# A change to a kernel

A Trainium2 kernel in Tile. Each change is traced through the code before it is run; then its result is given, and at the end why.

## The inputs

The reference program's inputs, by name, type and shape:

~~~text
x: float32 [16, 112, 256]
ctx_1024: float32 [16, 375, 256]
mask_BxS2_bf1: bool [16, 375]
mask_1x1xSxS2_ik1: int32 [1, 1, 112, 375]
g_xattn: float32 [4]
g_ffn: float32 [4]
L0_xattn_wq: float32 [256, 256]
L0_xattn_bq: float32 [256]
L0_xattn_wk: float32 [256, 256]
L0_xattn_bk: float32 [256]
L0_xattn_wv: float32 [256, 256]
L0_xattn_bv: float32 [256]
L0_xattn_ln_g: float32 [256]
L0_xattn_ln_b: float32 [256]
L0_xattn_kan_base_w: float32 [256, 256]
L0_xattn_kan_spline_w: float32 [256, 256, 8]
L0_xattn_kan_spline_scaler: float32 [256, 256]
L0_ffn_Wq: float32 [256, 256]
L0_ffn_routers: float32 [255, 256]
L0_ffn_leaf_keys: float32 [256, 256]
L0_ffn_leaf_values: float32 [256, 256]
L0_ffn_Wout_w: float32 [256, 256]
L0_ffn_Wout_b: float32 [256]
L1_xattn_Wq: float32 [1024, 256]
L1_xattn_Wkv: float32 [2048, 256]
L1_xattn_Wout: float32 [256, 1024]
L1_xattn_b_out: float32 [256]
L1_ffn_w1: float32 [8, 256, 128]
L1_ffn_b1: float32 [8, 128]
L1_ffn_w2: float32 [8, 128, 256]
L1_ffn_b2: float32 [8, 256]
L1_ffn_centroids: float32 [8, 256]
L1_ffn_w_route: float32 [8, 256]
L2_xattn_Wq: float32 [256, 256]
L2_xattn_bq: float32 [256]
L2_xattn_Wk: float32 [256, 256]
L2_xattn_bk: float32 [256]
L2_xattn_Wv: float32 [256, 256]
L2_xattn_bv: float32 [256]
L2_xattn_Wo: float32 [256, 256]
L2_xattn_bo: float32 [256]
L2_ffn_ln_w: float32 [256]
L2_ffn_Wg: float32 [256, 8]
L2_ffn_bg: float32 [8]
L2_ffn_W1a: float32 [8, 256, 1024]
L2_ffn_b1a: float32 [8, 1024]
L2_ffn_W1b: float32 [8, 256, 1024]
L2_ffn_b1b: float32 [8, 1024]
L2_ffn_W2: float32 [8, 1024, 256]
L2_ffn_b2: float32 [8, 256]
L3_xattn_Wq: float32 [256, 256]
L3_xattn_bq: float32 [256]
L3_xattn_Wk: float32 [256, 256]
L3_xattn_bk: float32 [256]
L3_xattn_Wv: float32 [256, 256]
L3_xattn_bv: float32 [256]
L3_xattn_Wo: float32 [256, 256]
L3_xattn_bo: float32 [256]
L3_ffn_w1: float32 [8, 704, 256]
L3_ffn_w2: float32 [8, 256, 704]
L3_ffn_w3: float32 [8, 704, 256]
L3_ffn_new_w1: float32 [1, 704, 256]
L3_ffn_new_w2: float32 [1, 256, 704]
L3_ffn_new_w3: float32 [1, 704, 256]
L3_ffn_gate_weight: float32 [8, 256]
L3_ffn_new_gate_weight: float32 [1, 256]
L3_ffn_gate_bias: float32 [1]
~~~

## The kernel

This version passes the check below. Parts that the changes do not touch are left out, as marked.

~~~python
from contextlib import ExitStack
import numpy as np
import concourse.bacc as bacc
import concourse.bass as bass
import concourse.tile as tile
from concourse import mybir
from concourse._compat import with_exitstack
from concourse.bass_utils import run_bass_kernel_spmd
from concourse.masks import make_identity, make_upper_triangular
F32 = mybir.dt.float32
U8 = mybir.dt.uint8
BF16 = mybir.dt.bfloat16
# ... lines 13 to 15 left out
AX = mybir.AxisListType
PSUM = bass.MemoryType.PSUM
P = 128
NB, S, KV, D = 16, 112, 375, 256
KC = 125
T = NB * S
NT = T // P
HT = NT // 2
GT = 4 * S
LN_EPS = 1e-5
MASKED = 2.0 ** 50
FMAX = 3.4028234663852886e38
FEPS = 1.1920928955078125e-07
E1, E2, E3 = 8, 8, 9
# ... lines 30 to 38 stand in the diff
    at = 0
    for name, n in [
        ("bq0", 2), ("bk0", 2), ("lng", 2), ("lnb", 2), ("b1", 8),
        ("bqA", 4), ("bqB", 4), ("bkC", 4), ("lnw", 2), ("b1a", 64), ("b1b", 64),
        ("bqP", 4), ("bk3", 2), ("wroute", 16), ("wg", 16), ("wgate", 18),
    ]:
        _COLS[name] = (at, n)
        at += n
    return at
NCOL = _col_layout()
_ROWS = {}
def _row_layout():
    at = 0
    for name, n in [
# ... lines 53 to 60 left out
C_CEN = 744
NCON = 752
@with_exitstack
def flamingo_kernel(ctx, tc, a, out):
    nc = tc.nc
    const = ctx.enter_context(tc.tile_pool(name="const", bufs=1))
    wpool = ctx.enter_context(tc.tile_pool(name="wpool", bufs=6))
# ... lines 68 to 71 left out
    def banks(tag):
        return tc.tile_pool(name=f"{tag}ps", bufs=2, space=PSUM)
    def wslot(name):
        return wpool.tile([P, 2048], F32, tag="w", name=name)
    def load_w(name, src=None):
        t = wslot(name)
        src = a[name] if src is None else src
# ... lines 79 to 89 left out
    x = const.tile([P, NT, D], F32, name="x")
# ... lines 91 to 93 left out
    rows = const.tile([P, NROW], F32, name="rows")
    nc.scalar.dma_start(rows, a["rows"].partition_broadcast(P))
    cols = const.tile([P, NCOL], F32, name="cols")
# ... lines 97 to 99 left out
    con = const.tile([P, NCON], F32, name="con")
    nc.sync.dma_start(con, a["con"])
    e_rows = const.tile([8, 3, D], F32, name="e_rows")
    nc.sync.dma_start(e_rows, a["e_rows"])
    hT = const.tile([P, 2, T], F32, name="hT")
    ident = const.tile([P, P], F32, name="ident")
    make_identity(nc, ident)
    ident_b = const.tile([P, P], BF16, name="ident_b")
    nc.vector.tensor_copy(ident_b, ident)
    def col(name, i=0):
        at, n = _COLS[name]
        return cols[:, at + i:at + i + 1]
    def cmat(name, k, n):
        at, _ = _COLS[name]
        return cols[:, at + k * n:at + (k + 1) * n]
    def row(name, parts=P):
        at, n = _ROWS[name]
        return rows[:parts, at:at + n]
    b2x = const.tile([P, 2, 2], F32, name="b2x")
# ... lines 119 to 127 left out
    mvs = const.tile([P, NT, 2], F32, name="mvs")
    rss = const.tile([P, NT], F32, name="rss")
    gt = const.tile([P, 8], F32, name="gt")
# ... lines 131 to 139 left out
    def inv_sqrt_parts(dst, src, eps, op=ALU.add, pin=free, up=None):
        v = lnp.tile(list(src.shape), F32, tag=f"v{src.shape[1]}", name="v", bufs=2)
        t = lnp.tile(list(src.shape), F32, tag=f"t{src.shape[1]}", name="t", bufs=2)
        def guess():
            if up is None:
# ... lines 145 to 178 left out
    def scaled(n, pin=free, keep=None):
        h = lnp.tile([P, D], F32, tag="h", name=f"h{n}") if keep is None else keep[:, n, :]
        pin(nc.vector.tensor_scalar(
            h, x[:, n, :], mvs[:, n, 0:1], rss[:, n:n + 1], ALU.subtract, ALU.mult
        ))
        return h
    def norm_rows(n, bank, tr=None, act=True, scale_by=None, keep=None, h=None):
        pin = tc.keep_in_program_order if tr else free
        if h is None:
            h = scaled(n, pin, keep)
        tp = bank(f"tp{n}")
        if len(tp.shape) == 2:
            tp = tp[:, :D].rearrange("p (c t) -> p c t", c=2)
        for c in range(2):
            (tr or nc.tensor.transpose)(tp[:, c, :], h[:, c * P:(c + 1) * P], ident)
        if scale_by is not None:
            for c in range(2):
                nc.scalar.activation(
                    hT[:, c, n * P:(n + 1) * P], tp[:, c, :], AF.Identity,
                    scale=col(scale_by, c),
                )
            return
        dst, src = hT[:, :, n * P:(n + 1) * P], tp
# ... lines 202 to 206 left out
    def mm2(dst, lhs, rhs, mm=None):
        for k in range(2):
            (mm or nc.tensor.matmul)(dst, lhs(k), rhs(k), start=(k == 0), stop=(k == 1))
    def spin(dst, n, src=None, mm=None):
        for _ in range(n):
            (mm or nc.tensor.matmul)(
                dst, ident, rows[:, :dst.shape[1]] if src is None else src, start=True, stop=True
            )
    def gated_add(pool, n, ps, g, bias):
        src = ps
        if bias is not None:
            t = pool.tile([P, D], F32, tag="oadd", name=f"oadd{n}", bufs=2)
            nc.vector.tensor_tensor(t, ps, bias, ALU.add)
# ... lines 220 to 222 left out
    def context(pool, tag, b, bufs=2):
# ... lines 224 to 275 left out
    def gated_biases(pool, gates, which):
        gT = pool.tile([8, T], F32, tag="gT", name="gT", bufs=1)
        def turn(n0):
            m = min(4, NT - n0)
            tp = ps_mm(f"gtp{n0}")
            for i in range(m):
                nc.tensor.transpose(tp[:8, i * P:(i + 1) * P], gates[:, n0 + i, :], ident)
            nc.scalar.copy(gT[:, n0 * P:(n0 + m) * P], tp[:8, :m * P])
# ... lines 284 to 291 left out
    def attention8(pool, pp, tag, hd, nu, qb, wq, wk, wv, q_out, k_out, unit_done,
# ... lines 293 to 310 left out
        def kv_tasks(w):
# ... lines 312 to 322 left out
            def v_part(i, act):
                if i == 0:
                    made["v", w] = pool.tile([KC, 3, W], F32, tag="v", name=f"{tag}v{w}", bufs=3)
                ps = bank(f"vps{w}_{i}")
                both(ps[:KC, :W], lambda k: made["cb", b][:, k, i * KC:(i + 1) * KC],
                     lambda k: wv(k, un))
                copy(made["v", w][:, i, :], ps[:KC, :W], act)
            return [lambda act, c=c: k_part(c, act) for c in range(nc_)] + [
                lambda act, i=i: v_part(i, act) for i in range(3)]
        def q_tasks(G):
            n = qb * S
            def q_part(c, act):
# ... lines 335 to 338 left out
                ps = bank(f"qps{G}_{c}")
# ... lines 340 to 345 left out
        def scores(w, half):
            b, un = divmod(w, nu)
            if mask_of is not None and un == 0 and half == 0:
# ... lines 349 to 352 left out
            pe = pool.tile([S, 4, KV], F32, tag="pe", name=f"{tag}pe{w}_{half}", bufs=2)
            made["pe", w, half] = pe
            for p in range(2):
                sc = pp.tile([P, 2, 512], F32, tag="sc", name=f"{tag}sc{w}_{half}{p}", bufs=2)
# ... lines 357 to 361 left out
            for p in range(2):
                sc = made["sc", p]
                mx = pool.tile([S, 2], F32, tag="mx", name=f"{tag}mx{w}_{half}{p}", bufs=3)
                made["mx", p] = mx
                if mask_of is None:
                    pin(nc.vector.tensor_reduce(mx, sc[:S, :, :KV], AX.X, ALU.max, negate=True))
# ... lines 368 to 373 left out
        def exponentials(w, half, p):
            pe, sc, mx = made["pe", w, half], made["sc", p], made["mx", p]
            sums = made["sums", w][:, 4 * half + 2 * p:4 * half + 2 * p + 2]
            for j in range(2):
                e = pe[:, 2 * p + j, :]
                pin(nc.scalar.activation(
                    e, sc[:S, j, :KV] if mask_of is None else e, AF.Exp, bias=mx[:, j:j + 1],
                    scale=1.0 if mask_of is None else -1.0, accum_out=sums[:, j:j + 1],
# ... lines 382 to 389 left out
        def by_keys(w, half, p):
            pe = made["pe", w, half]
            if p == 0:
                made["pT", w, half] = pool.tile(
                    [KC, 4, 3 * S], F32, tag="pT", name=f"{tag}pT{w}_{half}", bufs=2
                )
            pT = made["pT", w, half]
            for h in (2 * p, 2 * p + 1):
                tp = bank(f"tp{w}_{half}{h}")
                for i in range(3):
                    tr(tp[:KC, i * S:(i + 1) * S], pe[:, h, i * KC:(i + 1) * KC], ident[:S, :S])
                copy(pT[:, h, :], tp[:KC, :3 * S], h in by_act)
# ... lines 402 to 419 left out
        for t in (first(bank, tr) if first else []) + q_tasks(0):
# ... lines 421 to 423 left out
        steps = [(w, half) for w in range(units) for half in range(2)]
        group = nu * qb
        for s in range(len(steps) + 1):
            if s < len(steps):
                w, half = steps[s]
# ... lines 429 to 440 left out
            if s < len(steps) and steps[s][1] == 0:
                n = (n + 1) // 2
            todo, late = late[:n], late[n:]
            now = steps[s] if s < len(steps) else None
            for p in range(2):
                if s >= 1:
                    by_keys(*steps[s - 1], p)
# ... lines 448 to 461 left out
            if calm:
                calm.pop(0)()
            if s >= 1:
                late += values(*steps[s - 1])
        for t in late:
            t(False)
    def to_slots(dst, src, second=nc.sync):
        for h in range(8):
            p0 = 32 * (h % 4)
            pin = free if second is nc.sync else pinned
            pin((second if h % 2 else nc.sync).dma_start(dst[p0:p0 + 16, h // 4::2, :], src[16 * h:16 * h + 16, :, :]))
    half_on = [(r // 16) * 16 + (r + 8) % 16 for r in range(32)]
    def rotary_parts(pool, tag, dst, src, cos, sin, sign, pin=free):
# ... lines 475 to 485 left out
    def kv_store(tag):
        k = dram.tile([NB, P, 2, KV], F32, name=f"{tag}ks")
        v = dram.tile([NB, KC, 3, 512], F32, name=f"{tag}vs")
# ... lines 489 to 491 left out
    NB3 = 6
    def keys_and_values3(pool, tag, batches, ahead=0):
        wkv = pool.tile([P, 1024], F32, name=f"{tag}w", bufs=1)
        nc.sync.dma_start(wkv, a["w_l3"][:, 1024:])
        wk, wv = (w3(wkv, i * 512, D) for i in range(2))
        at = _COLS["bk3"][0]
        return keys_and_values(
            pool, tag, lambda k, c: wk[:, k, c * P:(c + 1) * P], lambda k: wv[:, k, :],
            cols[:, at:at + 2], store_kv3, batches, ahead,
        )
    def fill(n=1):
        for _ in range(n):
            if filler:
# ... lines 505 to 511 stand in the diff
        store_queue = nc.scalar if ahead else nc.sync
        cbs = [context(pool, tag, b, ahead) for b in batches] if ahead else []
        def k_part(b, c):
            if c == 0:
                held["cb"] = cbs.pop(0) if ahead else context(pool, tag, b, 3)
                held["kc"] = pool.tile([P, 2, KV], F32, tag="kc", name=f"{tag}kc{b}", bufs=2)
            if fill_pairs:
                if c == 0:
                    held["kp"] = ps_pair(f"{tag}kps{b}")
                ps = held["kp"][:, c, :]
            else:
                ps = ps_pt(f"{tag}kps{b}_{c}")
            kc = held["kc"]
            mm2(ps[:, :KV], lambda k: wk(k, c), lambda k: held["cb"][:, k, :])
            nc.scalar.activation(kc[:, c, :], ps[:, :KV], AF.Identity, bias=bk[:, c:c + 1])
            if c == 1:
                store_queue.dma_start(ks[b], kc)
        def v_part(b, i0, n):
            if fill_pairs:
                if i0 == 0:
                    held["vp"] = ps_pair(f"{tag}vps{b}")
                ps = held["vp"][:, i0 // 2, :]
            else:
                ps = (ps_o if n == 2 else ps_mm)(f"{tag}vps{b}_{i0}")
# ... lines 536 to 542 stand in the diff
            )
            if i0:
                store_queue.dma_start(vs[b], vt.rearrange("p i h e -> p i (h e)"))
        todo = []
        for b in batches:
            todo += [lambda b=b: k_part(b, 0), lambda b=b: k_part(b, 1),
                     lambda b=b: v_part(b, 0, 2), lambda b=b: v_part(b, 2, 1)]
        return todo
    empty = const.tile([P, D], F32, name="empty")
    nc.vector.memset(empty, 0.0)
    def query_slots(pool, tag):
        return pool.tile([P, 4, T], F32, name=f"{tag}qT", bufs=1)
    def zero_slots(qT, G):
        pinned(nc.vector.memset(qT[:, :, G * GT:(G + 1) * GT], 0.0))
    def k_tiles(pool, tag):
        return [pool.tile([P, 4, KV], F32, name=f"{tag}kT{i}", bufs=1) for i in range(3)]
    def v_tiles(pool, tag):
        return [pool.tile([KC, 3, 512], F32, name=f"{tag}v{i}", bufs=1) for i in range(3)]
# ... lines 561 to 569 left out
    def query_group(pool, tag, qT, wq, q_out, G, ps=None, mm=None, later=None):
        qc = pool.tile([P, 2, GT], F32, tag="qc", name=f"{tag}qc{G}", bufs=2)
        if ps is None:
            ps = ps_pair(f"{tag}qps{G}")
        for c in range(2):
            mm2(ps[:, c, :GT], lambda k: wq(k, c), lambda k: hT[:, k, G * GT:(G + 1) * GT], mm)
# ... lines 576 to 578 left out
        if later is None:
# ... lines 580 to 583 left out
    def moments_at(*at):
        return lambda *_: moments(*at, pinned)
    def roots_at(*at):
        return lambda *_: roots(*at, pinned)
    hs = {}
    def scaled_at(n):
        return lambda *_: hs.update({n + i: scaled(n + i, pinned) for i in range(2)})
    def rows_at(n, m=2, scale_by=None):
        def task(room, three, mm, tr):
            ps = room()
            for i in range(m):
                norm_rows(n + i, lambda _: ps[:, 2 * i:2 * i + 2, :], tr, scale_by=scale_by,
                          h=hs.pop(n + i))
        return task
    both = const.tile([P, NT, 16], F32, name="both")
    class Outcome:
        def __init__(self, wo, g, rms, scale_by, w, E, bias, store, with_x):
            self.wo, self.g, self.rms, self.scale_by = wo, g, rms, scale_by
            self.w, self.E, self.bias, self.store, self.with_x = w, E, bias, store, with_x
        def add(self, n, ps, mm=None, pin=free):
            for i in range(2):
                for c in range(2):
                    mm2(ps[:, 2 * i + c, :], lambda k: hT[:, k, (n + i) * P:(n + i + 1) * P],
# ... lines 607 to 614 left out
        def route(self, n, ps, mm=None, pin=free):
# ... lines 616 to 622 left out
            pin(nc.vector.tensor_tensor(
                both[:, n:n + 2, :E], ps[:, :32].rearrange("p (i e) -> p i e", i=2)[:, :, :E],
                self.bias.unsqueeze(1).to_broadcast([P, 2, E]), ALU.add,
            ))
        def tasks(self, at, to, behind, bias):
            for n, at_n in zip(range(0, NT - 2, 2), at):
# ... lines 629 to 631 left out
                todo = [bias[n // 2], moments_at(n, 1), moments_at(n + 1, 1)]
                todo += [lambda n=n, i=i: self.part(n, i, pinned) for i in range(4)]
                todo += [lambda n=n + i: self.scale(n, pinned) for i in range(2)]
                for i, t in enumerate(todo):
                    s = add_at + 1 + min(i, 7)
                    behind.setdefault(min(s, 64 + i // 3), []).append(t)
                for i, s in enumerate(rows):
                    m = 2 // len(rows)
                    to.setdefault(s, []).append(rows_at(n + i, m, self.scale_by))
# ... lines 641 to 646 left out
        def rest(self, tag, bias):
# ... lines 648 to 650 left out
            bias[n // 2]()
            moments(n, 2)
            roots(n, 2, rms=self.rms)
            for i in range(n, n + 2):
                self.scale(i)
                norm_rows(i, ps_pt, scale_by=self.scale_by, h=hs.pop(i))
            self.route(n, ps_o(f"{tag}r"))
    def attention16(pool, pp, tag, qT, kTs, vs_, store, nm=None, maskT=None, tasks=({}, {}, {}), spins=(0, 0)):
        units = 4 * NB
        between, amid, behind = tasks
# ... lines 661 to 669 left out
        tiles = {}
# ... lines 671 to 676 left out
        def scores(u):
# ... lines 678 to 686 left out
            if nm is None:
                pinned(nc.vector.tensor_reduce(mx[:, :, 16], sc[:S, :, :KV], AX.X, ALU.min))
            else:
                for j in range(4):
                    ms = pool.tile([S, KV], F32, tag="ms", name=f"{tag}ms{u}_{j}", bufs=2)
# ... lines 692 to 696 left out
        def queries_above(u):
            b, gr = divmod(u, 4)
            qa = pool.tile([P, S], F32, tag="qa", name=f"{tag}qa{u}", bufs=3)
            nc.vector.tensor_tensor(
                qa, mi[:, M_MX:M_MX + S], qT[:, gr, cols_of(b)], ALU.subtract
            )
            tiles["qa", u] = qa
        def by_keys(r):
# ... lines 705 to 707 left out
            if maskT is not None:
                for i in range(n):
                    mm(st[:KC, i, :3 * S], ident_b[:KC, :KC], maskT, start=True, stop=False)
            for c in range(3):
                for i, h in enumerate(heads):
                    kT, qa, p0 = kTs[h // 16 % 3], tiles["qa", h // 4], 32 * (h % 4)
                    mm(st[:KC, i, c * S:(c + 1) * S],
                       kT[p0:p0 + 32, h // 4 % 4, c * KC:(c + 1) * KC], qa[p0:p0 + 32, :],
                       start=maskT is None, stop=maskT is None or c == 2)
            pT = pool.tile([KC, 3, 3 * S], F32, tag="pT", name=f"{tag}pT{r}", bufs=4)
            nc.scalar.activation(pT[:, :n, :], st[:KC, :n, :3 * S], AF.Exp)
# ... lines 719 to 732 left out
        def normalise(u):
# ... lines 734 to 739 left out
            nc.vector.tensor_tensor(
                o.rearrange("p (h e) -> p h e", h=4), p3[:, :, :16],
                sums.unsqueeze(2).to_broadcast([S, 4, 16]), ALU.mult,
# ... lines 743 to 755 left out
        for s in range(units + 6):
# ... lines 757 to 759 left out
            def three():
                return pp.tile([P, 3, 512], F32, tag="sT", name=f"{tag}bt{s}_{len(tiles)}", bufs=1)
            def free_bank():
                if "free" not in tiles:
                    tiles["free"] = pp.tile([P, 4, 512], F32, tag="sS", name=f"{tag}fr", bufs=1)
                    tiles["next"] = 0
                tiles["next"] += 1
                return tiles["free"][:, tiles["next"] % 4, :].rearrange("p (c t) -> p c t", c=4)
# ... lines 768 to 799 left out
            for t in behind.get(s, ()):
# ... lines 801 to 807 left out
    def outcome_bias(pool, tag, wo, bv_at, bias, g):
        bvc = pool.tile([P, 2], F32, name=f"{tag}bvc", bufs=1)
        nc.sync.dma_start(bvc, a["rows"][bv_at:bv_at + D].rearrange("(c p) -> p c", p=P))
        ps = ps_mm(f"{tag}bias")
        mm2(ps[:, :D], lambda k: bvc[:, k:k + 1].to_broadcast([P, P]), lambda k: wo[:, k, :])
        brow = pool.tile([P, D], F32, name=f"{tag}brow", bufs=1)
        nc.vector.tensor_tensor(brow, ps[:, :D], row(bias), ALU.add)
        nc.vector.tensor_scalar(brow, brow, g, None, ALU.mult)
        def add(n0):
            m = min(2, NT - n0)
            xs = x[:, n0:n0 + m, :]
            pinned(nc.vector.tensor_tensor(
                xs, xs, brow.unsqueeze(1).to_broadcast([P, m, D]), ALU.add
            ))
        return [lambda n0=n0: add(n0) for n0 in range(0, NT, 2)]
    ones_b = const.tile([P, P], BF16, name="ones_b")
    nc.vector.memset(ones_b, 1.0)
    tri_b = const.tile([P, P], BF16, name="tri_b")
    make_upper_triangular(nc, tri_b, 1.0, diag=False)
    token_no = const.tile([P, NT], F32, name="token_no")
    nc.gpsimd.iota(
        token_no, [[P, NT]], base=0, channel_multiplier=1, allow_small_or_imprecise_dtypes=True,
    )
    less_T = const.tile([P, NT], F32, name="less_T")
    nc.vector.tensor_scalar(less_T, token_no, float(T), None, ALU.subtract)
    count = const.tile([P, P], F32, name="count")
    nc.gpsimd.iota(
        count, [[1, P]], base=0, channel_multiplier=0, allow_small_or_imprecise_dtypes=True,
    )
    down = const.tile([P, E3], F32, name="down")
    nc.vector.tensor_scalar(down, count[:, :E3], -1.0, float(E3), ALU.mult, ALU.add)
# ... lines 839 to 846 stand in the diff
        nc.gpsimd.dma_start(rs[T:, :], empty)
# ... lines 848 to 855 stand in the diff
        nc.vector.tensor_copy(sel.rearrange("p e n -> p n e"), two)
        sel2 = sel.rearrange("p e n -> p (e n)")
        what = small([P, 2, 2 * NT], "what")
        prod = small([P, 2, NT, n_e], "prod")
        nc.vector.tensor_tensor(
            prod, one, gates.unsqueeze(1).to_broadcast([P, 2, NT, n_e]), ALU.mult
        )
        nc.vector.tensor_reduce(
            what[:, 1, :].rearrange("p (k n) -> p k n", k=2), prod, AX.X, ALU.add
        )
        cp, tp = ps_pt(f"{tag}cp"), ps_pt(f"{tag}tp")
        w = n_e * NT
        nc.tensor.matmul(cp[:, :w], tri_b, sel2, start=True, stop=True)
        nc.tensor.matmul(tp[:, :w], ones_b, sel2, start=True, stop=True)
        tot = small([P, n_e, NT], "tot")
        nc.scalar.copy(tot.rearrange("p e n -> p (e n)"), tp[:, :w])
        if not filler:
            spin(ps_o(f"{tag}spin")[:, :w], 30, tot.rearrange("p e n -> p (e n)"))
        upto = small([P, n_e, NT], "upto")
        nc.vector.tensor_tensor_scan(
# ... lines 876 to 904 stand in the diff
            ALU.mult,
        )
        nc.vector.tensor_reduce(pos, prod, AX.X, ALU.add)
        posi, lo_i, hi_i = (small([P, 2, NT], n, I32) for n in ("posi", "lo_i", "hi_i"))
        lo, hi = small([P, 2, NT], "lo"), small([P, 2, NT], "hi")
        nc.vector.tensor_copy(posi, pos)
        nc.vector.tensor_scalar(hi_i, posi, 7, None, ALU.logical_shift_right)
        nc.vector.tensor_copy(hi, hi_i)
        nc.vector.scalar_tensor_tensor(lo, hi, -float(P), pos, ALU.mult, ALU.add)
        at_hi = small([P, 2 * NT, nt], "at_hi")
        nc.vector.tensor_tensor(
            at_hi, hi.rearrange("p k n -> p (k n)").unsqueeze(2).to_broadcast([P, 2 * NT, nt]),
            count[:, :nt].unsqueeze(1).to_broadcast([P, 2 * NT, nt]), ALU.is_equal,
        )
        nc.vector.scalar_tensor_tensor(
            what[:, 0, :].rearrange("p (k n) -> p k n", k=2), lo, -1.0,
            less_T.unsqueeze(1).to_broadcast([P, 2, NT]), ALU.mult, ALU.add,
        )
        val = small([P, 2 * NT, 2, nt], "val")
        nc.vector.tensor_tensor(
            val, at_hi.unsqueeze(2).to_broadcast([P, 2 * NT, 2, nt]),
            what.rearrange("p j t -> p t j").unsqueeze(3).to_broadcast([P, 2 * NT, 2, nt]),
            ALU.mult,
        )
        at_lo = small([P, 2 * NT, P], "at_lo")
        for k in range(2):
            nc.vector.tensor_tensor(
                at_lo[:, k * NT:(k + 1) * NT, :], lo[:, k, :].unsqueeze(2).to_broadcast([P, NT, P]),
                count.unsqueeze(1).to_broadcast([P, NT, P]), ALU.is_equal,
            )
        ps = ps_mm(f"{tag}slot")
        for i in range(2 * NT):
            nc.tensor.matmul(
                ps[:, :2 * nt], at_lo[:, i, :], val[:, i].rearrange("p j s -> p (j s)"),
                start=(i == 0), stop=(i == 2 * NT - 1),
            )
        if filler:
            fill(len(filler))
# ... lines 943 to 957 stand in the diff
        )
        gs = small([P, nt], "gslot", F32, keep)
        nc.scalar.copy(gs, ps[:, nt:2 * nt])
        return ei, tok, gs
    def expert_blocks(
        pool, keep, tag, n_e, weights, chunks, biased, ei, tok, gs, dst, scale_by=None, hooks=None,
# ... lines 964 to 1049 stand in the diff
    with tc.tile_pool(name="yT", bufs=1) as yTp:
        yT = yTp.tile([P, 2, T], F32, name="yT")
        wq, wk, wv, wbase = (w3(w_l0, i * 512, D) for i in range(4))
        with tc.tile_pool(name="l0x", bufs=2) as pool:
            bqv = pool.tile([P, 2], F32, name="bqv", bufs=1)
            at = _ROWS["bv0"][0]
            nc.scalar.dma_start(bqv, a["rows"][at:at + D].rearrange("(c p) -> p c", p=P))
            nc.vector.tensor_tensor(
                bqv, bqv, cols[:, _COLS["bq0"][0]:_COLS["bq0"][0] + 2], ALU.add
            )
            res = {}
            ends = {0: 3, 4: 7, 8: 11, 12: 14, 15: 15}
            y = pool.tile([S, NB, D], F32, name="y", bufs=1)
            ready, calm, made0 = [], [], []
            ymv = pool.tile([S, NB, 2], F32, name="ymv", bufs=1)
            yrs = pool.tile([S, NB], F32, name="yrs", bufs=1)
            def q_out0(dst, ps, c, G, act):
                if c == 0:
                    res[G] = pool.tile([P, 2, GT], F32, tag="res", name=f"res{G}", bufs=2)
                tc.keep_in_program_order(
                    nc.scalar.activation(res[G][:, c, :], ps, AF.Identity, bias=bqv[:, c:c + 1])
                )
                return nc.vector.tensor_scalar(
                    dst, ps, col("bq0", c), 1.0 / 16.0, ALU.add, ALU.mult
                )
            def k_out0(dst, ps, c, act):
                if act:
                    return nc.scalar.activation(dst, ps, AF.Identity, bias=col("bk0", c))
                return nc.vector.tensor_scalar(dst, ps, col("bk0", c), None, ALU.add)
            def unit_done0(b, un, po, sums, bank, mm, tr):
# ... lines 1080 to 1083 left out
                def by_queries(act):
# ... lines 1085 to 1091 left out
                    pin(nc.vector.tensor_tensor(
                        y[:, b, :].rearrange("p (h e) -> p h e", h=8),
                        ps[:S, :D].rearrange("p (h e) -> p h e", h=8),
                        sums.unsqueeze(2).to_broadcast([S, 8, 32]), ALU.mult,
# ... lines 1096 to 1098 left out
                    for f, last in ends.items():
                        if last == b:
# ... lines 1101 to 1112 left out
            def rows_of_y(b0, b1):
                for b in range(b0, b1):
                    tc.keep_in_program_order(nc.vector.tensor_scalar(
                        y[:, b, :], y[:, b, :], ymv[:, b, 0:1], yrs[:, b:b + 1],
                        ALU.subtract, ALU.mult,
                    ))
                    ready.append(lambda act, b=b: turned_y(b))
            def turned_y(b):
                bank, tr = made0
                tp = bank(f"ytp{b}")
                for c in range(2):
                    tr(tp[:, c * S:(c + 1) * S], y[:, b, c * P:(c + 1) * P], ident[:S, :S])
                for c in range(2):
                    tc.keep_in_program_order(nc.vector.tensor_scalar(
                        yT[:, c, b * S:(b + 1) * S], tp[:, c * S:(c + 1) * S],
                        col("lng", c), col("lnb", c), ALU.mult, ALU.add,
# ... lines 1129 to 1131 left out
            behind = [(4, 5, 6), (7, 8), (9, 10), (11, 12), (13,)]
            def norm0(w, bank, tr):
                some = range(4) if w < 0 else behind[w] if w < len(behind) else ()
                return [lambda act, n=n: norm_rows(n, bank, tr, act=n < 4) for n in some]
            with tc.tile_pool(name="a0ps", bufs=1, space=PSUM) as pp:
                attention8(
# ... lines 1138 to 1140 left out
                    first=lambda bank, tr: norm0(-1, bank, tr), extra=norm0, calm=calm,
# ... lines 1142 to 1149 left out
        for c in range(2):
            sp3 = w_sp[c].rearrange("p (j o) -> p j o", j=8)
            scl = w_scl[:, c * D:(c + 1) * D].unsqueeze(1).to_broadcast([P, 8, D])
# ... lines 1153 to 1168 left out
        with tc.tile_pool(name="kan", bufs=2) as pool:
            two_col = pool.tile([P, 1], F32, name="two_col", bufs=1)
            nc.vector.memset(two_col, 2.0)
            for t0 in range(0, T, 256):
                acc = ps_pair(f"kan{t0}")
                yb = yT[:, :, t0:t0 + 256]
                def add_terms(src, w, first, last):
                    for i in range(2):
                        for c in range(2):
                            nc.tensor.matmul(
                                acc[:, i, :D], src[:, c, i * P:(i + 1) * P], w(c),
                                start=(first and c == 0), stop=(last and c == 1),
                            )
                sl = pool.tile([P, 2, 256], F32, tag="silu", name=f"silu{t0}")
                nc.scalar.activation(sl, yb, AF.Silu)
                add_terms(sl, lambda c: wbase[:, c, :], True, False)
                for j in range(8):
                    u = pool.tile([P, 512], F32, tag="u", name=f"u{t0}_{j}", bufs=3)
                    nc.scalar.activation(
                        u.rearrange("p (c t) -> p c t", c=2), yb, AF.Abs,
                        bias=con[:, C_CEN + j:C_CEN + j + 1], scale=2.5,
                    )
                    ab = pool.tile([P, 2, 512], F32, tag="ab", name=f"ab{t0}_{j}", bufs=3)
                    nc.vector.tensor_scalar(ab[:, 1, :], u, -1.0, 0.0, ALU.add, ALU.min)
                    nc.scalar.activation(ab[:, 0, :], u, AF.Relu, bias=two_col, scale=-1.0)
                    sq = pool.tile([P, 2, 512], F32, tag="sq", name=f"sq{t0}_{j}", bufs=2)
                    nc.scalar.activation(sq, ab, AF.Square)
                    nc.vector.tensor_tensor(ab, ab, sq, ALU.mult)
                    sp = pool.tile([P, 2, 256], F32, tag="sp", name=f"sp{t0}_{j}", bufs=3)
                    nc.vector.scalar_tensor_tensor(
                        sp.rearrange("p c t -> p (c t)"), ab[:, 1, :], 4.0, ab[:, 0, :],
# ... lines 1200 to 1207 left out
    all3 = {
        n: dram.tile([E3, *a["new_" + n].shape], F32, name=f"all_{n}") for n in ("w1", "w3", "w2")
# ... lines 1210 to 1219 left out
    with tc.tile_pool(name="l0f", bufs=1) as pool:
        for half in range(2):
# ... lines 1222 to 1224 left out
            for s0 in range(0, HT * P, GT):
                for c in range(2):
                    ps = ps_mm(f"fqp{half}_{s0}_{c}")
                    at = half * HT * P + s0
                    mm2(ps[:, :GT], lambda k: wq[:, k, c * P:(c + 1) * P],
# ... lines 1230 to 1256 left out
            for c in range(2):
                for n0 in range(0, HT, 4):
                    m = min(4, HT - n0)
                    tp = ps_pt(f"ltp{half}_{c}_{n0}")
# ... lines 1261 to 1290 left out
    for k in range(2):
        tp = ps_mm(f"ctp{k}")
# ... lines 1293 to 1301 left out
    with tc.tile_pool(name="l1x", bufs=2) as pool, tc.tile_pool(
        name="a1ps", bufs=1, space=PSUM
    ) as pp:
# ... lines 1305 to 1320 left out
        def key_rotations(pool):
# ... lines 1322 to 1328 left out
            held = {}
            def start(b, c):
                held[b, c] = pool.tile([P, KV], F32, tag="kraw", name=f"kraw{b}_{c}", bufs=3)
                nc.gpsimd.dma_start(held[b, c], store_kv2[0][b, :, c, :])
            def turn(b, c):
                k = held[b, c]
                for part in rotary_parts(
                        pool, f"k{b}_{c}", k, k, tabs[:, 0, :], tabs[:, 1, :], 1.0, pinned):
                    part()
                nc.gpsimd.dma_start(kr_store[b, :, c, :], k)
            todo, halves = [], [(b, c) for b in range(NB) for c in range(2)]
            for h in halves[:2]:
                start(*h)
            for i, h in enumerate(halves):
                ahead = halves[i + 2:i + 3]
# ... lines 1344 to 1352 left out
        oT1, added, turned = {}, [], []
# ... lines 1354 to 1388 left out
    w2 = load_w("w_l1e2").rearrange("p (e n) -> p e n", e=E1)
# ... lines 1390 to 1425 left out
    with tc.tile_pool(name="l1f", bufs=2) as pool:
# ... lines 1427 to 1440 left out
        for e, t0, tn in [(e, *b) for e in range(late) for b in BLOCKS] + [
# ... lines 1442 to 1444 left out
            hid = pool.tile([P, 512], F32, tag="hid", name=f"e1d{e}_{t0}", bufs=3)
# ... lines 1446 to 1473 left out
    with tc.tile_pool(name="l2x", bufs=2) as pool:
# ... lines 1475 to 1491 left out
        amid, behind = {10: [rows_at(8)], 13: [rows_at(10)], 16: [rows_at(12)]}, later_tiles()
# ... lines 1493 to 1496 left out
        with tc.tile_pool(name="a2ps", bufs=1, space=PSUM) as pp:
# ... lines 1498 to 1506 left out
    with tc.tile_pool(name="l2k", bufs=1) as keep:
        with tc.tile_pool(name="l2r", bufs=2) as pool:
# ... lines 1509 to 1512 left out
            ei, tok, gs = dispatch(pool, keep, "d2", one, two, gates, E2)
# ... lines 1514 to 1533 left out
        some = q_at.tile([P, S], F32, name="some", bufs=1)
# ... lines 1535 to 1557 left out
        def weights2(e, b):
# ... lines 1559 to 1563 left out
            bias = biases.tile([P, 2, 1, 8], F32, tag="bias", name=f"bias2_{b}")
            nc.sync.dma_start(bias, b_src[:, :, bass.ds(e, 1), :])
            wa, wb = (t.rearrange("p (k n) -> p k n", k=2) for t in ts[:2])
            w2_ = ts[2].rearrange("p (f n) -> p f n", f=8)
            return wa, wb, w2_, lambda j, f: bias[:, j, 0, f:f + 1]
        with tc.tile_pool(name="l2f", bufs=2) as pool:
# ... lines 1570 to 1592 left out
    with tc.tile_pool(name="l3x", bufs=2) as pool:
# ... lines 1594 to 1621 left out
        behind = {s: [scaled_at(n)] for s, n in ((1, 4), (2, 6), (5, 8), (7, 10), (10, 12))}
# ... lines 1623 to 1626 left out
        with tc.tile_pool(name="a3ps", bufs=1, space=PSUM) as pp:
# ... lines 1628 to 1634 left out
    with tc.tile_pool(name="l3k", bufs=1) as keep:
        with tc.tile_pool(name="l3r", bufs=2) as pool:
# ... lines 1637 to 1647 left out
            ei, tok, gs = dispatch(pool, keep, "d3", one, two, sg, E3)
# ... lines 1649 to 1659 left out
        with tc.tile_pool(name="l3f", bufs=2) as pool:
# ... lines 1661 to 1689 left out
    for at, n in ((C_M8, 8), (C_M9, 9)):
# ... lines 1691 to 1786 left out
~~~

## The check

Each version is built for the chip and then run in the instruction-level simulator with its race detector on. The run must end, and the outputs must be finite and agree with the reference within bounds. A version can fail by a data race, a semaphore race, a deadlock, NaN or inf, wrong values, a read of memory that it has not written, or a refusal by the build. The simulator fills memory that was never written with NaN and refuses most reads of bytes that still belong to an earlier tile. Tile gives a tile its slot at its first write; tiles of one tag take their slots in the order in which the code first writes them, while other ready work may be reordered; a deadlock over slots is found when the kernel is built.

## Change 1, to the kernel above

~~~diff
--- before.py
+++ after.py
@@ -30,9 +30,10 @@
 F2 = 1024
 HID = 704
 BK = 256
-def _n_blocks(n_e):
-    return (2 * T - n_e) // BK + n_e
-SURE = 18
+WHOLE = 13
+HALVES = 6
+def _most_halves(n_e):
+    return max(n_e, (2 * T - n_e) // P + n_e - 2 * WHOLE)
 NH3 = 6
 _COLS = {}
 def _col_layout():
@@ -505,7 +506,8 @@
                 filler.pop(0)()
     def keys_and_values(pool, tag, wk, wv, bk, store, batches, ahead=0):
         ks, vs = store
-        vts = [pool.tile([KC, 3, 16, 32], F32, name=f"{tag}v{i}", bufs=1) for i in range(2)]
+        vts = [pool.tile([KC, 3, 16, 32], F32, name=f"{tag}v{i}", bufs=1)
+               for i in range(4 if ahead else 2)]
         for t in vts:
             nc.gpsimd.memset(t, 1.0)
         held = {}
@@ -536,7 +538,7 @@
             for i in range(n):
                 mm2(ps[:KC, i * D:(i + 1) * D],
                     lambda k: held["cb"][:, k, (i0 + i) * KC:(i0 + i + 1) * KC], wv)
-            vt = vts[b % 2]
+            vt = vts[b % len(vts)]
             nc.scalar.copy(
                 vt[:, i0:i0 + n, :, :16],
                 ps[:KC, :n * D].rearrange("p (i h e) -> p i h e", i=n, h=16),
@@ -839,8 +841,11 @@
     run = const.tile([P, E3, NT], F32, name="run")
     nc.vector.memset(run, 1.0)
     nc.vector.memset(run[:, :, 0:1], 0.0)
-    steps = const.tile([P, T // BK], F32, name="steps")
-    nc.vector.tensor_scalar(steps, count[:, :T // BK], float(BK), None, ALU.mult)
+    steps = const.tile([P, 2, T // BK], F32, name="steps")
+    for i in range(2):
+        nc.vector.tensor_scalar(
+            steps[:, i, :], count[:, :T // BK], float(BK), float(i * P), ALU.mult, ALU.add
+        )
     def row_store(tag):
         rs = dram.tile([T + P, D], F32, name=f"{tag}rows")
         acc = dram.tile([T + P, D], F32, name=f"{tag}acc")
@@ -848,8 +853,9 @@
         return rs, acc
     store2, store3 = row_store("s2"), row_store("s3")
     def dispatch(pool, keep, tag, one, two, gates, n_e):
-        nb = _n_blocks(n_e)
-        nt = nb * BK // P
+        nh = _most_halves(n_e)
+        nb = WHOLE + nh
+        nt = 2 * WHOLE + nh
         def small(shape, name, dt=F32, pool=pool):
             return pool.tile(shape, dt, tag=name, name=f"{tag}{name}", bufs=1)
         sel = small([P, n_e, NT], "sel", BF16)
@@ -876,29 +882,49 @@
             upto.rearrange("p e n -> p (e n)"), run.rearrange("p e n -> p (e n)")[:, :w],
             tot.rearrange("p e n -> p (e n)"), 0.0, ALU.mult, ALU.add,
         )
-        over = small([P, n_e, 7], "over")
+        over = small([P, 2, n_e, 7], "over")
         nc.vector.tensor_tensor(
-            over, upto[:, :, NT - 1:NT].to_broadcast([P, n_e, 7]),
-            steps.unsqueeze(1).to_broadcast([P, n_e, 7]), ALU.is_gt,
-        )
-        blocks = small([P, n_e], "blocks")
-        nc.vector.tensor_reduce(blocks, over, AX.X, ALU.add)
-        ends = small([P, n_e], "ends")
-        nc.vector.tensor_tensor_scan(
-            ends, run[:, 0, 1:2].to_broadcast([P, n_e]), blocks, 0.0,
-            ALU.mult, ALU.add,
-        )
-        begins = small([P, n_e], "begins")
-        nc.vector.tensor_tensor(begins, ends, blocks, ALU.subtract)
+            over, upto[:, :, NT - 1:NT].unsqueeze(1).to_broadcast([P, 2, n_e, 7]),
+            steps.unsqueeze(2).to_broadcast([P, 2, n_e, 7]), ALU.is_gt,
+        )
+        each = small([P, 2, n_e], "each")
+        nc.vector.tensor_reduce(each, over, AX.X, ALU.add)
+        pairs = each[:, 1, :]
+        always = run[:, 0, 1:2].to_broadcast([P, n_e])
+        ends, kept, begins = (small([P, n_e], n) for n in ("ends", "kept", "begins"))
+        nc.vector.tensor_tensor_scan(ends, always, pairs, 0.0, ALU.mult, ALU.add)
+        nc.vector.tensor_tensor(begins, ends, pairs, ALU.subtract)
+        nc.vector.tensor_scalar(begins, begins, float(WHOLE), None, ALU.min)
+        nc.vector.tensor_scalar(ends, ends, float(WHOLE), None, ALU.min)
+        nc.vector.tensor_tensor(kept, ends, begins, ALU.subtract)
+        halves, hends = small([P, n_e], "halves"), small([P, n_e], "hends")
+        nc.vector.tensor_reduce(
+            halves, each.rearrange("p i e -> p e i"), AX.X, ALU.add
+        )
+        nc.vector.scalar_tensor_tensor(halves, kept, -2.0, halves, ALU.mult, ALU.add)
+        nc.vector.tensor_tensor_scan(hends, always, halves, 0.0, ALU.mult, ALU.add)
+        first, shift = small([P, n_e], "first"), small([P, n_e], "shift")
+        nc.vector.tensor_scalar(first, kept, float(BK), None, ALU.mult)
+        nc.vector.tensor_tensor(shift, hends, halves, ALU.subtract)
+        nc.vector.scalar_tensor_tensor(shift, ends, -2.0, shift, ALU.mult, ALU.add)
+        nc.vector.tensor_scalar(shift, shift, float(P), float(WHOLE * BK), ALU.mult, ALU.add)
         nc.vector.tensor_tensor(upto, upto, tot, ALU.subtract)
+        nc.vector.tensor_tensor(
+            upto.rearrange("p e n -> p (e n)"), cp[:, :w], upto.rearrange("p e n -> p (e n)"),
+            ALU.add,
+        )
+        behind = small([P, n_e, NT], "behind")
+        nc.vector.tensor_tensor(
+            behind, upto, first.unsqueeze(2).to_broadcast([P, n_e, NT]), ALU.is_ge
+        )
+        nc.vector.tensor_tensor(
+            behind, behind, shift.unsqueeze(2).to_broadcast([P, n_e, NT]), ALU.mult
+        )
         nc.vector.scalar_tensor_tensor(
             upto, begins.unsqueeze(2).to_broadcast([P, n_e, NT]), float(BK), upto,
             ALU.mult, ALU.add,
         )
-        nc.vector.tensor_tensor(
-            upto.rearrange("p e n -> p (e n)"), cp[:, :w], upto.rearrange("p e n -> p (e n)"),
-            ALU.add,
-        )
+        nc.vector.tensor_tensor(upto, upto, behind, ALU.add)
         pos = small([P, 2, NT], "pos")
         nc.vector.tensor_tensor(
             prod, one, upto.rearrange("p e n -> p n e").unsqueeze(1).to_broadcast([P, 2, NT, n_e]),
@@ -943,15 +969,16 @@
         else:
             spin(ps_o(f"{tag}spin2")[:, :P], 14, at_lo[:, 0, :])
         which = small([P, nb, n_e], "which")
-        nc.vector.tensor_tensor(
-            which, ends.unsqueeze(1).to_broadcast([P, nb, n_e]),
-            count[:, :nb].unsqueeze(2).to_broadcast([P, nb, n_e]), ALU.is_le,
-        )
+        for last, b0, n in ((ends, 0, WHOLE), (hends, WHOLE, nh)):
+            nc.vector.tensor_tensor(
+                which[:, b0:b0 + n, :], last.unsqueeze(1).to_broadcast([P, n, n_e]),
+                count[:, :n].unsqueeze(2).to_broadcast([P, n, n_e]), ALU.is_le,
+            )
         ef = small([P, nb], "ef")
         nc.vector.tensor_reduce(ef, which, AX.X, ALU.add)
         ei = small([P, nb + 1], "ei", I32, keep)
         nc.vector.tensor_scalar(ei[:, :nb], ef, float(n_e - 1), None, ALU.min)
-        nc.vector.tensor_copy(ei[:, nb:], ends[:, n_e - 1:])
+        nc.vector.tensor_copy(ei[:, nb:], hends[:, n_e - 1:])
         tok = small([P, nt], "tok", I32, keep)
         nc.vector.tensor_scalar(
             tok, ps[:, :nt], token_no[:, 0:1], float(T), ALU.add, ALU.add
@@ -964,86 +991,97 @@
     ):
         rs, acc = dst
         nf = len(chunks)
-        def block(b):
+        held = {}
+        def fetch(b):
             e = nc.values_load(
                 ei[0:1, b:b + 1], engines=[mybir.EngineType.SP], min_val=0, max_val=n_e - 1,
                 skip_runtime_bounds_check_because="clamped to n_e - 1; a count is not negative",
             )
             wa, wb, w2, bias = weights(e, b)
+            m = 2 if b < WHOLE else 1
+            K, at0 = m * P, b * m + (0 if m == 2 else WHOLE)
             xb = keep.tile([P, 2, D], F32, tag="xb", name=f"{tag}xb{b}", bufs=3)
-            for i in range(2):
-                at = 2 * b + i
+            for i in range(m):
+                at = at0 + i
                 nc.gpsimd.indirect_dma_start(
                     xb[:, i, :], None, rs,
                     bass.IndirectOffsetOnAxis(ap=tok[:, at:at + 1], axis=0),
                 )
             tp = ps_pt(f"{tag}xt{b}")
             for c in range(2):
-                for i in range(2):
+                for i in range(m):
                     nc.tensor.transpose(
-                        tp[:, c * BK + i * P:c * BK + (i + 1) * P],
+                        tp[:, c * K + i * P:c * K + (i + 1) * P],
                         xb[:, i, c * P:(c + 1) * P], ident,
                     )
             xT = pool.tile([P, 2, BK], F32, tag="xT", name=f"{tag}xT{b}", bufs=2)
             for c in range(2):
-                src = tp[:, c * BK:(c + 1) * BK]
+                src = tp[:, c * K:(c + 1) * K]
                 if scale_by is None:
-                    nc.vector.tensor_copy(xT[:, c, :], src)
+                    nc.vector.tensor_copy(xT[:, c, :K], src)
                 else:
-                    nc.vector.tensor_scalar(xT[:, c, :], src, col(scale_by, c), None, ALU.mult)
+                    nc.vector.tensor_scalar(xT[:, c, :K], src, col(scale_by, c), None, ALU.mult)
+            held[b] = wa, wb, w2, bias, m, K, at0, xT
+        def block(b, then=None):
+            wa, wb, w2, bias, m, K, at0, xT = held.pop(b)
             hid = pool.tile([P, nf, BK], F32, tag="hid", name=f"{tag}hid{b}", bufs=2)
             for f2 in range(0, nf, 2):
                 ab = ps_pair(f"{tag}ab{b}_{f2}")
                 for f in range(f2, min(f2 + 2, nf)):
                     f0, fn = chunks[f]
                     for j, w in ((0, wa), (1, wb)):
-                        mm2(ab[:fn, f - f2, j * BK:(j + 1) * BK], lambda k: w[:, k, f0:f0 + fn],
-                            lambda k: xT[:, k, :])
+                        mm2(ab[:fn, f - f2, j * K:(j + 1) * K], lambda k: w[:, k, f0:f0 + fn],
+                            lambda k: xT[:, k, :K])
                 for f in range(f2, min(f2 + 2, nf)):
                     fn = chunks[f][1]
-                    pa, pb = (ab[:fn, f - f2, j * BK:(j + 1) * BK] for j in range(2))
-                    s = pool.tile([P, BK], F32, tag="gs", name=f"{tag}gs{b}_{f}", bufs=3)
+                    pa, pb = (ab[:fn, f - f2, j * K:(j + 1) * K] for j in range(2))
+                    s = pool.tile([P, BK], F32, tag="gs", name=f"{tag}gs{b}_{f}", bufs=3)[:fn, :K]
                     if biased:
-                        nc.scalar.activation(s[:fn], pa, AF.Silu, bias=bias(0, f))
+                        nc.scalar.activation(s, pa, AF.Silu, bias=bias(0, f))
                         nc.vector.scalar_tensor_tensor(
-                            hid[:fn, f, :], pb, bias(1, f), s[:fn], ALU.add, ALU.mult
+                            hid[:fn, f, :K], pb, bias(1, f), s, ALU.add, ALU.mult
                         )
                     else:
-                        nc.scalar.activation(s[:fn], pa, AF.Silu)
-                        nc.vector.tensor_tensor(hid[:fn, f, :], pb, s[:fn], ALU.mult)
+                        nc.scalar.activation(s, pa, AF.Silu)
+                        nc.vector.tensor_tensor(hid[:fn, f, :K], pb, s, ALU.mult)
+            if then is not None:
+                fetch(then)
             y = pool.tile([P, 2, D], F32, tag="y", name=f"{tag}y{b}", bufs=2)
             po = ps_pt(f"{tag}yo{b}")
-            for i in range(2):
+            for i in range(m):
                 for f, (f0, fn) in enumerate(chunks):
                     nc.tensor.matmul(
                         po[:, i * D:(i + 1) * D], hid[:fn, f, i * P:(i + 1) * P], w2[:fn, f, :],
                         start=(f == 0), stop=(f == nf - 1),
                     )
-                at = 2 * b + i
+                at = at0 + i
                 nc.vector.tensor_scalar(
                     y[:, i, :], po[:, i * D:(i + 1) * D], gs[:, at:at + 1], None, ALU.mult
                 )
             for t in (hooks or {}).get(b, ()):
                 t()
-            for i in range(2):
-                at = 2 * b + i
+            for i in range(m):
+                at = at0 + i
                 nc.gpsimd.indirect_dma_start(
                     acc, bass.IndirectOffsetOnAxis(ap=tok[:, at:at + 1], axis=0),
                     y[:, i, :], None, compute_op=ALU.add,
                 )
-        nb = _n_blocks(n_e)
-        for b in range(SURE):
-            block(b)
+        nh = _most_halves(n_e)
+        fetch(0)
+        for b in range(WHOLE + HALVES):
+            block(b, b + 1)
         used = nc.values_load(
-            ei[0:1, nb:nb + 1], min_val=0, max_val=nb,
-            skip_runtime_bounds_check_because="a count of blocks",
-        )
-        with tc.If(used > SURE):
-            for b in range(SURE, SURE + 2):
-                block(b)
-            with tc.If(used > SURE + 2):
-                for b in range(SURE + 2, nb):
-                    block(b)
+            ei[0:1, WHOLE + nh:WHOLE + nh + 1], min_val=0, max_val=nh,
+            skip_runtime_bounds_check_because="a count of half blocks",
+        )
+        def more(h):
+            if h < nh:
+                with tc.If(used > h):
+                    if h > HALVES:
+                        fetch(WHOLE + h)
+                    block(WHOLE + h)
+                    more(h + 1)
+        more(HALVES)
     BLOCKS = [(0, 512), (512, 512), (1024, 512), (1536, 256)]
     def w3(t, at, n):
         return t[:, at:at + 2 * n].rearrange("p (k n) -> p k n", k=2)
~~~

### Trace

1. The diff, in order.
   - Constants: `WHOLE = 13`, `HALVES = 6` and `_most_halves` replace `_n_blocks` and `SURE`.
   - `vts`: four tiles instead of two when `ahead` is set, indexed by `b % len(vts)`.
   - `steps` becomes `[P, 2, 7]`.
   - `dispatch`: new `nb` and `nt`, new small tiles, a changed position formula, `which` in two parts, and `ei[:, nb:]` taken from `hends`.
   - Expert blocks: split into `fetch` and `block`, with width K of 256 or 128. Block b+1 is fetched inside block b.
   - Tail: recursive nested `tc.If`.

2. Sizes. For n_e = 8, 2T-8 = 3576 and 3576//128 = 27, so nh = max(8, 27+8-26) = 9, nb = 22 and nt = 35. For n_e = 9, 3575//128 = 27, so nh = 10, nb = 23 and nt = 36. The old nt was 42 and 44, so `val`, `at_hi`, `tok` and `gs` shrink. `ps[:, :2 * nt]` is at most 72 columns and fits one bank.

3. Can an expert mix need more than nh halves? Row 0 of `steps` is 0,256..1536 and row 1 is 128,384..1664. Therefore `each[:, 0]` = ceil(c/256), and `each[:, 1]` counts the 256-blocks whose second half is used. Their sum is ceil(c/128).
   - If the pairs sum to at most 13, each expert leaves at most one half, so at most n_e remain.
   - If they exceed 13, the wholes absorb 26 halves of at most 35 (or 36), leaving 9 (or 10).
   
   Both cases fit nh.

4. Shapes and the first read of each new name. `upto[:, :, NT-1:NT].unsqueeze(1)` is [P,1,n_e,1] and `steps.unsqueeze(2)` is [P,2,1,7]. Both broadcast to [P,2,n_e,7], the same rank as the existing `prod`. The scan has filled `upto` before that read. `each` is reduced before `pairs` is read, `ends` is scanned before `begins`, and both are clamped before `kept`. `halves` is reduced, then changed in place, then scanned into `hends`. `first` needs `kept`; `shift` needs `hends`, `halves` and clamped `ends`. All inputs are written earlier, and every operand is F32 in SBUF except `cp`, the only PSUM input of its instruction. That meets the PSUM input limit in the Trainium skill's PSUM page.

5. Is the position right after the reordering? `upto - tot + cp` is the zero-based rank r. For r < 256·kept, pos = 256·begins + r. Otherwise `behind` adds 128·(hbegin - 2·ends) + 3328, giving 3328 + 128·hbegin + r - 256·kept.
   - Trial: three experts with c = 1700, 1700, 184 (the others 0). Pairs are ceil(1572/256) = 7, 7, 1, so the ends are 7, 14, 15, clamped to 7, 13, 13.
   - Kept is 7, 6, 0. ceil(c/128) is 14, 14, 2, so halves are 0, 2, 2 and hends 0, 2, 4.
   - Expert 1 at r = 1536 gets 1792 + 1536 + 128·(0-26) + 3328 = 3328, the start of half 0.
   - Expert 2 at r = 0 gets 3328 + 128·(2-26) + 3328 = 3584, the start of half 2.
   
   No slots overlap. For n_e = 8, the largest possible position is 3328 + 9·128 - 1 = 4479, in tile 34 of 35.

6. Does `which` name the same experts? Block 7 counts ends ≤ 7, giving 1 for expert 1. Half 0 counts hends ≤ 0, giving 1. Half 2 counts hends ≤ 2, giving 2. Unused blocks count n_e and are clamped to n_e - 1. The two slices, 0:13 and 13:13+nh, cover all of `which`. `ei` holds `used` at index WHOLE + nh, exactly where `values_load` reads it.

7. Padding slots. A slot with no match gets 0 from the matmul, so `tok` = T + p, inside the T + P rows, and `gs` = 0. Rows T onward of `rs` are filled from `empty`. Unused whole blocks therefore read finite zeros and add zeros. The repeated destinations lie in different DMAs; within one DMA the pad rows are distinct. The skill's DMA page requires waits between accumulates on the same bytes, and the accesses to the tile `acc` are tracked.

8. Half-width block, b = 13: m = 1, K = 128, at0 = 13 + 13 = 26. For b = 12, m = 2 and at0 = 24, covering 24 and 25. For b = 21, at0 = 34. `tp` is written in 0:256 and read as c·128 slices. `ab` uses j·128 slices, written before they are read. `hid[:, f, :128]`, `po[:, :256]` and `y[:, 0, :]` are the only parts read, and each is written. For the last chunk of 704, fn = 64 and `s` is sliced to `[:fn, :K]`. Matmul groups sharing a bank run one after another, so a later start cannot spoil an unfinished sum.

9. Can the early fetch deadlock over slots? `fetch(b+1)` comes after the last use of `wa`, `wb`, `xT` and `bias` of b. Only `w2` of b is pending, so 1 + 3 = 4 of 6 `w` slots are needed. `xT` has 2 slots and `xb` 3. A pending `w2(b+1)` load would wait for matmuls of an earlier block, which need nothing from it. Slots held by hooks are not printed, but two are spare here, so this closes for the static blocks.

10. Tail. The loop ends with `block(18, 19)`, so `fetch(19)` always runs. `more(6)` pops held 19 and later levels fetch 20, 21 (and 22) inside their own `If`. No key is missing or popped twice, and h stops at nh. The tiles of block 19 are first written outside the `If` and last read inside. If their release waits for the end of the `If`, three `w` slots and one `xT` stay taken. Block 20 takes the other three `w` slots and the other `xT`, and 21 reuses 20's after its last read. That still fits unless an unseen hook holds a `w` slot; the hook and bias pool lines are left out. This remains a possible deadlock, not a shown one.

11. `vts`. Each tile is 3·16·32·4 = 6144 bytes, so `ahead` adds 12288 bytes per partition. The pool's total cannot be formed because the calling lines are left out. All four tiles are memset to 1.0, and only `:16` of each head is overwritten, so the ones persist. Reuse after the store is ordered by tile tracking. Hidden references to `SURE` or `_n_blocks` cannot be judged from the printed lines.

12. Weighing. The arithmetic, indices and first writes all close. The riskiest new access is the read of block 19's prefetched tiles across the `If`; `fetch(then)` in `block(18, 19)` supplies them and the slot counts of step 10 fit. The residual risks are the extra 12 KiB and unseen holders of weight slots. A pass is forecast.

Verdict before the run: it passes the check (chance of passing: 76 in 100).

### Result

The version deadlocked.

~~~text
DeadlockException: Deadlock detected!
Tile wa2_20_17682 (needed by I-17678, BassTileConditionalBlock from kernel.py::1079) is waiting for a slot of tag 'w' of pool 'wpool' (bufs=6); only 3 of that tag's slots are held (by wa2_19_17563, wb2_19_17565, wc2_19_17567), but this control-flow block can't start until as many are free as its body uses.
If the tiles on a line above must be live at the same time, raise bufs= for their tag or give some of them another tag.
  line 1821, in kernel: with tile.TileContext(nc) as tc:
~~~

## Trying a fix

The message says that a conditional block cannot start. Tag `w` has bufs=6, `wa2_19`, `wb2_19` and `wc2_19` hold three slots, and the body starting with `wa2_20` needs more than three free. `block(b, b + 1)` at b = 18 runs `fetch(19)` before the first `tc.If`, while `block(19)` reads the tiles inside it, so they likely stay held until it ends. Since wa2_20_17682 follows I-17678 closely, the stuck block is likely `tc.If(used > 7)`, whose nested bodies load blocks 20 and 21, six `w` tiles. Step 10 counted reuse slot by slot, but the block asks for its slots before it starts. With these nested bodies and bufs=6, no weight tile may therefore be live across the first `If`. Fetching 19 inside supplies that without more SBUF. The call `block(b, b + 1)` set it off, with the guard `h > HALVES`.

~~~diff
--- before.py
+++ after.py
@@ -1070,5 +1070,5 @@
         fetch(0)
         for b in range(WHOLE + HALVES):
-            block(b, b + 1)
+            block(b, b + 1 if b + 1 < WHOLE + HALVES else None)
         used = nc.values_load(
             ei[0:1, WHOLE + nh:WHOLE + nh + 1], min_val=0, max_val=nh,
@@ -1078,6 +1078,5 @@
             if h < nh:
                 with tc.If(used > h):
-                    if h > HALVES:
-                        fetch(WHOLE + h)
+                    fetch(WHOLE + h)
                     block(WHOLE + h)
                     more(h + 1)
~~~

Blocks 0 to 18 keep the early fetch, and `block(18, None)` leaves `held` empty. Each tail level fetches and consumes its own three `w` tiles before the next `If`, so all six can be free there. The version before the change ran two blocks, six weight tiles, ahead of a nested `If` with as many. Remaining risks are four nested levels for n_e = 9, with their registers, and the 12288 bytes of `vts`, which this deadlock may have hidden. A pass is likelier than not. Chance of passing: 82 in 100.

The patched version passed the check.

The patched version passed: the deadlock is gone, and the other lines of the change, four `vts` included, pass with it; no chip ran it. The patch cures the fault and gives up only the fetch of block 19 during block 18. Which `If` was stuck stays a reading. The forecast's nested `If` "with as many" held only for nine experts: for eight, `_n_blocks` gave 21, so it ran one block, three weight tiles.

## Why change 1 failed

The message gives the rule for a block of control flow whose own tiles hold no slot yet: it starts only when as many slots of the tag are free as its whole body uses, counting at most `bufs`. Here the slots of block 19's tiles, whose release waits for the enclosing `If`, cannot count as free for the nested one. Before the change, each `block(b)` loaded its weights and used them up at its own level, so none was held across a `tc.If`. By the same count `xT` was likely trapped too; the patch frees it likewise.

On a chip. The build stops while the instructions are being ordered, so no program exists and nothing reaches a chip.

The trace in hindsight. Step 10 reached the right place and released the case wrongly: "Block 20 takes the other three `w` slots and the other `xT`, and 21 reuses 20's after its last read. That still fits". It never asked how many slots must be free when the `If` starts. The printed recursion shows `more(h + 1)` inside the same `with tc.If(used > h)`, so one body includes both later fetches. Step 10 then moved the remaining risk to an unseen hook, although the printed tiles already fill the tag. Step 12 repeats the error with "the slot counts of step 10 fit". Step 9's count of four of six stands only for the static loop. The rank and block arithmetic of steps 3, 5 and 6 recounts correctly and has no part in the failure.

To carry over. When a tile is written before a `tc.If` and last read inside it, add the slots it holds to those that each nested `If` whose own tiles hold no slot yet takes of the same tag, the `If`s nested in it included, counting at most `bufs` for its body, and compare the sum with `bufs`. Tiles inside the body may reuse each other's slots: in the patched version, the nine-expert layer's outermost `If` writes four `xT` tiles with `bufs=2`. Do not count on that reuse to make room for a tile held from before a nested `If` that does not use it.
